# Masked graph attention over layer-normed ReLU features, with residual add

A Trainium2 kernel in raw Bass, and a series of changes to it. Each change is traced through the code, then its result is given.

The kernel normalises x into h in 16 chunks of 512 rows, splits the exponentiated scores into per-row `r_all` and per-column `g_all` and `q4`, and stores scaled h as `h_hi` and `h_lo`. ACT turns adjacency tiles into signs, PE transposes them, and the vector engine forms `W` as a maximum times the mask, which ACT and the vector engine split into `w_hi` and `w_lo` for PE to accumulate in `acc`. The first eight row blocks are swept in parts while later chunks are still being made, and their partial sums go through `stage` and the DRAM tensor `part`; the other eight blocks are done in one visit each. Each engine runs the same list of visits from `run`, and in each visit side work of the neighbouring visits is placed in numbered slots. Semaphore counts derived from the visit, step and chunk numbers order all buffers.

## The reference

~~~python
import numpy as np
import jax
import jax.numpy as jnp
def _softmax(x, axis=-1):
    return jax.nn.softmax(x, axis=axis)
def _gelu(x):
    return jax.nn.gelu(x, approximate=True)
def _silu(x):
    return jax.nn.silu(x)
def _sigmoid(x):
    return jax.nn.sigmoid(x)
def _layernorm(x, axis=-1, eps=1e-5):
    m = jnp.mean(x, axis=axis, keepdims=True)
    v = jnp.var(x, axis=axis, keepdims=True)
    return (x - m) / jnp.sqrt(v + eps)
def _scatter_add(tgt, idx, src, axis=0):
    return tgt.at[idx].add(src)
def _segment_sum(src, seg, n):
    return jax.ops.segment_sum(src, seg, n)
kernel_name = 'mk_adj_preln_d1_adj_256_915fe2'
def setup_inputs(seed: int = 0):
    np.random.seed(seed)
    _w = jnp.asarray
    def _rec_inputs():
        import jax
        import jax.numpy as jnp
        _gk = jax.random.key(seed)
        x = -0.0005207 + 1.001 * jax.random.normal(jax.random.fold_in(_gk, 1), (8192, 256), jnp.float32)
        _w = (1.0 + jnp.arange(8192, dtype=jnp.float32)) ** -0.5
        _w = _w / _w.mean()
        _pij = jnp.clip(0.00195312 * _w[:, None] * _w[None, :], 0.0, 1.0)
        _a = jax.random.uniform(jax.random.fold_in(_gk, 2), (8192, 8192)) < _pij
        adj = _a.astype(jnp.int32)
        return x, adj
    x, adj = _rec_inputs()
    def _L0_gnn_setup():
        import jax, jax.numpy as jnp
        import numpy as np
        N, D = (8192, 256)
        NEG_BIG = -9000000000000000.0
        key = jax.random.key(seed)
        k1, k2, k3 = jax.random.split(key, 3)
        h = jax.random.normal(k1, (N, D), dtype=jnp.float32)
        adj = jax.random.randint(k2, (N, N), 0, 2, dtype=jnp.int32)
        bound = np.sqrt(6.0 / (2 * D + 1)).astype(np.float32)
        a = jax.random.uniform(k3, (2 * D, 1), dtype=jnp.float32, minval=-bound, maxval=bound)
        return {'h': h, 'adj': adj, 'a': a}
    _L0_gnn_all = _L0_gnn_setup()
    _L0_gnn_in = {k: v for k, v in _L0_gnn_all.items() if k in ('a', )}
    del _L0_gnn_all
    return {
        "x": x,
        "adj": adj,
        "L0_gnn_a": _L0_gnn_in["a"],
    }
def reference(x, adj, L0_gnn_a):
    import jax
    import jax.numpy as jnp
    def _L0_gnn_ref(h, adj, a):
        import jax, jax.numpy as jnp
        import numpy as np
        N, D = (8192, 256)
        NEG_BIG = -9000000000000000.0
        d = h.shape[1]
        h1 = h @ a[:d]
        h2 = h @ a[d:]
        e = jax.nn.leaky_relu(h1 + h2.T, negative_slope=0.01)
        attention = jnp.where(adj > 0, e, NEG_BIG)
        attention = jax.nn.softmax(attention, axis=1)
        return attention @ h
    h = jnp.maximum(_layernorm(x, axis=-1), 0.0)
    x = x + _L0_gnn_ref(h, adj, L0_gnn_a)
    return x
_drawn_inputs = setup_inputs
def setup_inputs(seed=0):
    import zlib
    import numpy as np
    out = dict(_drawn_inputs(seed))
    spreads = {}
    factors = {}
    for name, (base, spread) in spreads.items():
        noise = np.random.default_rng([zlib.crc32(name.encode()), seed]).standard_normal(out[name].shape)
        drawn = base * np.exp(spread * noise) if base else spread * noise
        out[name] = jnp.asarray(drawn.astype(out[name].dtype))
    for name, factor in factors.items():
        out[name] = (out[name] * factor).astype(out[name].dtype)
    return out
~~~

## The kernel

This version passes the check below.

~~~python
import concourse.bass as bass
from concourse import mybir
from contextlib import ExitStack
from collections import namedtuple
Visit = namedtuple("Visit", "v n0 b c0 its prev pb f pa make made nxt head tail")
def masked_graph_attention(nc, x, adj, a, out):
    f32, f32r, i32, i8 = mybir.dt.float32, mybir.dt.float32r, mybir.dt.int32, mybir.dt.int8
    f8 = mybir.dt.float8e5
    ALU = mybir.AluOpType
    ACT = mybir.ActivationFunctionType
    ds = bass.ds
    P = 128
    N, D = x.shape
    G = 4
    BLK = P * G
    NB = N // BLK
    NT = N // P
    CI, PI = 2, 4
    NTOT = NB * NB // CI
    PAIR = 2 * BLK
    WC = D + 2
    HL, LL = 4, 2
    TAIL = 6
    EPS = 1e-5
    SLOPE = 0.01
    HEADROOM = 35.0
    Q = NB // 4
    SH = NB // 2
    NPART = 2 * SH
    NFIN = 2 * SH
    WIDE, REST = NB // CI, NB // CI // 2
    x_w = x.rearrange("(c p e) d -> c p e d", p=P, e=G)
    x_t = x.rearrange("(b t p) d -> b p t d", p=P, t=G)
    out_t = out.rearrange("(b t p) d -> b p t d", p=P, t=G)
    adj_v = adj.rearrange("(b t p) j -> b p t j", p=P, t=G)
    a_row = a.rearrange("k o -> o k")
    part = nc.dram_tensor("part_sums", (SH, P, G, WC), f32, kind="Internal").ap()
    r_dram = nc.dram_tensor("r_rows", (NB, BLK), f32, kind="Internal").ap()
    r_cols = r_dram.rearrange("c (p e) -> c p e", e=G)
    ctx = ExitStack()
    with ctx:
        def sb(name, shape, dt):
            return ctx.enter_context(nc.sbuf_tensor(name, shape, dt))
        def pb(name, shape, dt):
            return ctx.enter_context(nc.psum_tensor(name, shape, dt))
        def sem(name):
            return ctx.enter_context(nc.semaphore(name))
        h_hi = sb("h_hi", [P, NT, WC], f32r)
        h_lo = sb("h_lo", [P, NT, D], f32r)
        adj_in = sb("adj_in", [P, CI, G, BLK], i32)
        mask8 = sb("mask8", [P, CI, G, BLK], f8)
        x_last = adj_in[:, 0, 0:2, :].rearrange("p u j -> p (u j)").bitcast(f32).rearrange("p (e d) -> p e d", e=G)
        mask_words = mask8[:, :, :, :].rearrange("p c t j -> p (c t j)").bitcast(f32).rearrange(
            "p (c t w) -> p c t w", c=CI, t=G)
        W = sb("W", [P, 2, PAIR], f32)
        w_hi = sb("w_hi", [P, HL, PAIR], f32r)
        w_lo = sb("w_lo", [P, LL, PAIR], f32r)
        r_rep = sb("r_rep", [P, 2, BLK], f32)
        ident = sb("ident", [P, P], f32)
        ones = sb("ones", [P, P], f32)
        xb = sb("xb", [P, G, D], f32)
        xo = sb("xo", [P, G, WC], f32)
        hq = sb("hq", [P, G, D], f32)
        hb = sb("hb", [P, G, D], f32)
        stage = sb("stage", [P, G, WC], f32)
        hsum = sb("hsum", [P, D], f32)
        hmean, hshare = hb[:, 0, :], hb[:, 1, :]
        x_bufs = [xb[:, :, :], xo[:, :, 0:D]]
        h_bufs = [hb[:, :, :], stage[:, :, 0:D]]
        prior = xo[:, :, :]
        r_all = sb("r_all", [P, NT], f32)
        g_all = sb("g_all", [P, NT], f32)
        q4 = sb("q4", [P, CI, G], f32)
        bst = sb("bst", [P, CI, G, 6], f32)
        mv = sb("mv", [P, CI, G, 2], f32)
        rstd = sb("rstd", [P, CI, G], f32)
        nmean = sb("nmean", [P, G], f32)
        shift = sb("shift", [P, CI, G], f32)
        zeros = sb("zeros", [P, G], f32)
        mhalf = sb("mhalf", [P, G], f32)
        h12 = sb("h12", [P, CI, 2, G], f32)
        anorm = sb("anorm", [P, 2], f32)
        nshift = sb("nshift", [P, 2], f32)
        nn = sb("nn", [P, 1], f32)
        dsum = sb("dsum", [P, G], f32)
        eps = sb("eps", [P, G], f32)
        half = sb("half", [P, 2], f32)
        zrow = sb("zrow", [P, G], f32)
        den = sb("den", [P, G], f32)
        rinv = sb("rinv", [P, G], f32)
        acc = pb("acc", [P, G, 512], f32)
        T = pb("T", [P, CI, BLK], f32)
        T8 = T[:, :, :].rearrange("p c w -> p (c w)").bitcast(i8).rearrange("p (c i e) -> p c e i", c=CI, e=G)
        a_ps = pb("a_ps", [P, 2 * D], f32)
        hs_ps = pb("hs_ps", [P, 512], f32)
        hs_acc = hs_ps[:, 0:D]
        r_first = acc[:, G - 1, :]
        s_a = sem("a_loaded")
        s_aps = sem("a_in_psum")
        s_adj = [sem(f"adj_loaded{i}") for i in range(CI)]
        s_x = [sem("x_even_loaded"), sem("x_odd_loaded")]
        s_xres = sem("x_rows_of_block_loaded")
        s_xlast = sem("x_of_last_block_loaded")
        s_tail = sem("last_block_step")
        s_rd = sem("r_stored")
        s_rr = sem("r_rep_loaded")
        s_r0 = sem("r_rep_first_ready")
        s_lay = sem("r_first_laid_out")
        s_const = sem("constants_ready")
        s_pool = sem("pool_step")
        s_mask = sem("mask_ready")
        s_gate = sem("convert_gate")
        s_pgate = sem("scale_gate")
        s_lgate = sem("load_gate")
        s_hq = sem("h_scaled")
        s_vgate = sem("aggregate_gate")
        s_T = sem("mask_transposed")
        s_w = sem("w_ready")
        s_hi = sem("hi_ready")
        s_lo = sem("lo_ready")
        s_used = sem("pair_used")
        s_acc = sem("acc_done")
        s_free = sem("acc_evacuated")
        s_part = sem("part_stored")
        s_prior = sem("prior_part_loaded")
        s_add = sem("prior_part_added")
        s_den = sem("den_step")
        s_rinv = sem("rinv_ready")
        s_fin = sem("finish_step")
        s_y = sem("rows_normalised")
        s_o = sem("out_ready")
        s_out = sem("out_stored")
        s_bn = sem("bn_done")
        s_st = sem("stats_ready")
        s_rs = sem("rstd_ready")
        s_z = sem("normed_tiles")
        s_dot = sem("row_sums_done")
        s_ex = sem("exps_ready")
        s_hsum = sem("h_summed_by_tensor")
        s_hs = sem("h_summed_by_pool")
        s_hm = sem("h_total_ready")
        s_hh = sem("h_hi_ready")
        s_hl = sem("h_lo_ready")
        s_ns = sem("nshift_ready")
        s_mean = sem("h_mean_ready")
        block = ctx.enter_context(nc.Block())
        def run(eng, steps, h_made=None, h_summed=None):
            def visit(V):
                steps(V, V.n0, V.c0, True, False)
                if V.its > 2:
                    with eng.Fori(1, V.its - 1) as it:
                        steps(V, V.n0 + it, V.c0 + it * CI, False, False)
                steps(V, V.n0 + V.its - 1, V.c0 + (V.its - 1) * CI, False, True)
            def quarter(v, q, prev, make=False, made=False, nxt=None, head=False, turn=False):
                visit(Visit(v=v, n0=2 * v, b=v - SH * q, c0=Q * q, its=Q // CI, prev=prev,
                            pb=SH - 1 if turn else v - 1 - SH * q, f=None,
                            pa=v - SH - 1, make=v + 3 if make else None,
                            made=v + 2 if made else None, nxt=v + 1 - SH * q if nxt is None else nxt,
                            head=head, tail=False))
            def finals(m, prev):
                n0 = 2 * NPART + (REST + WIDE) * m
                visit(Visit(v=NPART + 2 * m, n0=n0, b=m, c0=NB // 2, its=REST, prev=prev, pb=m + SH - 1, f=2 * m - 1,
                            pa=SH - 1, make=None, made=None, nxt=m + SH,
                            head=False, tail=False))
                tail = isinstance(m, int) and m == SH - 1
                visit(Visit(v=NPART + 2 * m + 1, n0=n0 + REST, b=m + SH, c0=0, its=WIDE, prev="rest", pb=m, f=2 * m,
                            pa=SH + m, make=None, made=None, nxt=None if tail else m + 1,
                            head=False, tail=tail))
            quarter(0, 0, None, head=True)
            quarter(1, 0, "first", make=True)
            with eng.Fori(2, SH - 1) as v:
                quarter(v, 0, "first", make=True, made=True)
            quarter(SH - 1, 0, "first", make=True, made=True, nxt=0)
            quarter(SH, 1, "first", make=True, made=True, turn=True)
            with eng.Fori(SH + 1, NB - 3) as v:
                quarter(v, 1, "added", make=True, made=True)
            quarter(NB - 3, 1, "added", made=True)
            if h_made is not None:
                h_made()
            quarter(NB - 2, 1, "added")
            quarter(NB - 1, 1, "added", nxt=0)
            if h_summed is not None:
                h_summed()
            finals(0, "added")
            with eng.Fori(1, SH - 1) as m:
                finals(m, "full")
            finals(SH - 1, "full")
        @block.sync
        def _(sp):
            def load_x(c, parity, wait):
                if wait:
                    sp.wait_ge(s_z, G * (c - 1))
                sp.dma_start(x_bufs[parity], x_w[c]).then_inc(s_x[parity], 16)
            def load_more_x(c):
                sp.wait_ge(s_z, G * c)
                sp.sem_inc(s_lgate, 1)
                sp.dma_start(x_bufs[0], x_w[c]).then_inc(s_x[0], 16)
            def load_adj(b, c, n, kc, wait):
                if wait:
                    sp.wait_ge(s_mask, n * CI + kc - 1)
                    sp.sem_inc(s_lgate, 1)
                sp.dma_start(adj_in[:, kc, :, :], adj_v[b, :, :, ds(c * BLK, BLK)]).then_inc(s_adj[kc], 16)
            def load_r(V):
                if V.head:
                    sp.wait_ge(s_aps, 1)
                    sp.wait_ge(s_dot, 2 * G * Q + 2)
                    sp.wait_ge(s_rd, 16 * 2)
                else:
                    sp.wait_ge(s_rd, 16 * (V.nxt + 1))
                    sp.sem_inc(s_lgate, 1)
                    sp.wait_ge(s_w, PI * V.n0)
                    sp.sem_inc(s_lgate, 1)
                    sp.wait_ge(s_rr, 16 * V.v)
                sp.sem_inc(s_lgate, 1)
                sp.dma_start(r_rep[:, (V.v + 1) % 2, :], r_dram[ds(V.nxt, 1), :].partition_broadcast(P)).then_inc(
                    s_rr, 16)
            def steps(V, n, c, first, last):
                if V.head and first:
                    load_x(0, 0, False)
                    sp.dma_start(r_rep[:, 1, :], a_row.partition_broadcast(P)).then_inc(s_a, 16)
                    load_x(1, 1, False)
                for kc in range(CI):
                    if V.head and not first:
                        load_x(c + kc, kc, True)
                    load_adj(V.b, c + kc, n, kc, not (V.head and first))
                    if V.make is not None and first and kc == 0:
                        load_more_x(V.make)
                    if V.nxt is not None and last and kc == (1 if V.head else 0):
                        load_r(V)
            run(sp, steps)
            sp.wait_ge(s_mask, NTOT * CI - 1)
            sp.dma_start(x_last, x_t[NB - 1]).then_inc(s_xlast, 16)
            for t in range(G):
                sp.wait_ge(s_tail, TAIL * (t + 1))
                sp.dma_start(out_t[NB - 1][:, t, :], x_last[:, t, :]).then_inc(s_out, 16)
            sp.wait_ge(s_out, 16 * (NFIN - 1 + G))
        @block.gpsimd
        def _(pool):
            nc.gpsimd.memset(ident[:], 0.0).then_inc(s_pool, 1)
            nc.gpsimd.memset(ones[:], 1.0)
            nc.gpsimd.memset(mhalf[:], -0.5)
            nc.gpsimd.memset(half[:], 0.5)
            nc.gpsimd.memset(eps[:], EPS)
            nc.gpsimd.memset(zeros[:], 0.0)
            nc.gpsimd.memset(hsum[:], 0.0).then_inc(s_hs, 1)
            pool.wait_ge(s_pool, 1)
            nc.gpsimd.affine_select(out=ident[:], in_=ident[:], compare_op=ALU.not_equal, fill=1.0, base=0,
                                    pattern=[[-1, P]], channel_multiplier=1).then_inc(s_const, 1)
            pool.wait_ge(s_const, 1)
            pool.wait_ge(s_dot, 2)
            nc.gpsimd.tensor_tensor(nshift[:], anorm[:], half[:], ALU.pow).then_inc(s_pool, 1)
            pool.wait_ge(s_pool, 2)
            nc.gpsimd.tensor_scalar(anorm[:], nshift[:], -float(D) ** 0.5, HEADROOM,
                                    ALU.mult, ALU.add).then_inc(s_pool, 1)
            pool.wait_ge(s_pool, 3)
            nc.gpsimd.tensor_scalar(nn[:], anorm[:, 0:1], anorm[:, 1:2], 0.0, ALU.min, ALU.min).then_inc(s_ns, 1)
            def norm(c, parity):
                pool.wait_ge(s_st, c + 1)
                if not isinstance(c, int) or c > 1:
                    pool.wait_ge(s_z, G * (c - 1) if isinstance(c, int) and c < Q else G * c)
                nc.gpsimd.tensor_tensor(rstd[:, parity, :], mv[:, parity, :, 1], eps[:], ALU.add).then_inc(s_pool, 1)
                if not isinstance(c, int) or c > 0:
                    pool.wait_ge(s_rs, c)
                nc.gpsimd.tensor_tensor(nmean[:], zeros[:], mv[:, parity, :, 0], ALU.subtract)
                pool.wait_ge(s_pool, 2 * c + 4)
                nc.gpsimd.tensor_tensor(rstd[:, parity, :], rstd[:, parity, :], mhalf[:], ALU.pow).then_inc(s_pool, 1)
                pool.wait_ge(s_pool, 2 * c + 5)
                nc.gpsimd.tensor_tensor(shift[:, parity, :], nmean[:], rstd[:, parity, :], ALU.mult).then_inc(s_rs, 1)
            def scale_h(c, parity):
                h = h_bufs[parity]
                pool.wait_ge(s_z, G * (c + 1))
                pool.wait_ge(s_ex, c + 1)
                if not isinstance(c, int) or c > 0:
                    pool.wait_ge(s_hl, c)
                pool.sem_inc(s_pgate, 1)
                for e in range(G):
                    last = nc.gpsimd.tensor_scalar(hq[:, e, :], h[:, e, :], q4[:, parity, e:e + 1], 1.0,
                                                   ALU.mult, ALU.mult)
                last.then_inc(s_hq, 1)
            def sum_rows(c):
                for e in range(G):
                    pool.wait_ge(s_hs, G * (c - Q) + e + 1)
                    nc.gpsimd.tensor_tensor(hsum[:], hsum[:], hb[:, e, :], ALU.add).then_inc(s_hs, 1)
            def rest_h(c, parity):
                pool.wait_ge(s_hh, c + 1)
                pool.wait_ge(s_hq, c + 1)
                tiles = ds(G * c, G)
                nc.gpsimd.tensor_tensor(h_lo[:, tiles, 0:D], hq[:, :, :], h_hi[:, tiles, 0:D].bitcast(f32),
                                        ALU.subtract)
                nc.gpsimd.tensor_tensor(h_hi[:, tiles, D + 1:WC],
                                        q4[:, parity, :].rearrange("p (e o) -> p e o", o=1),
                                        h_hi[:, tiles, D:D + 1].bitcast(f32), ALU.subtract).then_inc(s_hl, 1)
            def add_prior(V):
                pool.wait_ge(s_prior, 16 * (V.pa + 1))
                pool.wait_ge(s_free, G * V.v)
                nc.gpsimd.tensor_tensor(stage[:, :, :], stage[:, :, :], prior, ALU.add).then_inc(s_add, 1)
            def finish(f, t):
                i = G * f + t
                if t == 0:
                    pool.wait_ge(s_xres, 16 * (f + 1))
                pool.wait_ge(s_y, i + 1)
                nc.gpsimd.tensor_tensor(xb[:, t, :], xb[:, t, :], stage[:, t, 0:D], ALU.add).then_inc(s_fin, 1)
                pool.wait_ge(s_fin, i + 1)
                nc.gpsimd.tensor_tensor(xb[:, t, :], xb[:, t, :], hshare, ALU.add).then_inc(s_o, 1)
            def steps(V, n, c, first, last):
                if V.head and first:
                    norm(0, 0)
                    norm(1, 1)
                    scale_h(0, 0)
                    rest_h(0, 0)
                if V.head:
                    for kc in range(CI):
                        if c + kc + 2 < Q:
                            norm(c + kc + 2, kc)
                        if c + kc + 1 < Q:
                            scale_h(c + kc + 1, (kc + 1) % CI)
                            rest_h(c + kc + 1, (kc + 1) % CI)
                if V.made is not None and first:
                    scale_h(V.made, 0)
                    sum_rows(V.made)
                if V.prev in ("added", "rest") and first:
                    add_prior(V)
                if V.make is not None and first:
                    norm(V.make, 0)
                if V.made is not None and first:
                    rest_h(V.made, 0)
                if V.prev in ("full", "rest") and last:
                    for t in range(G):
                        finish(V.f, t)
            run(pool, steps)
        @block.scalar
        def _(act):
            def h_rows(c, parity, tiles):
                h = h_bufs[parity]
                xs = x_bufs[parity]
                if 0 in tiles:
                    act.wait_ge(s_rs, c + 1)
                    if isinstance(c, int) and c < Q:
                        if c > 1:
                            act.wait_ge(s_hl, c - 1)
                            act.wait_ge(s_hsum, c - 1)
                    else:
                        act.wait_ge(s_hl, c)
                        if isinstance(c, int) and c == Q:
                            act.wait_ge(s_hsum, Q)
                for e in tiles:
                    nc.scalar.activation(h[:, e, :], xs[:, e, :], ACT.Relu, bias=shift[:, parity, e:e + 1],
                                         scale=rstd[:, parity, e:e + 1]).then_inc(s_z, 1)
            def exps(c, parity):
                k = ds(G * c, G)
                act.wait_ge(s_dot, 2 * G * (c + 1) + 2)
                if isinstance(c, int) and c < Q:
                    if c == 0:
                        act.wait_ge(s_ns, 1)
                    if c > 1:
                        act.wait_ge(s_hl, c - 1)
                else:
                    act.wait_ge(s_hl, c)
                nc.scalar.activation(r_all[:, k], h12[:, parity, 0, :], ACT.Exp, bias=nn[:], scale=1.0 - SLOPE)
                nc.scalar.activation(g_all[:, k], h12[:, parity, 1, :], ACT.Exp, bias=nn[:], scale=SLOPE - 1.0)
                nc.scalar.activation(q4[:, parity, :], h12[:, parity, 1, :], ACT.Exp, bias=nn[:]).then_inc(s_ex, 1)
            def store_r(c):
                act.wait_ge(s_ex, c + 1)
                if not isinstance(c, int) or c > 0:
                    act.wait_ge(s_rd, 16 * c)
                act.dma_start(r_cols[c], r_all[:, ds(G * c, G)]).then_inc(s_rd, 16)
            def round_h(c, parity, tiles):
                h = h_bufs[parity]
                if 0 in tiles:
                    act.wait_ge(s_z, G * (c + 1))
                    act.wait_ge(s_ex, c + 1)
                for e in tiles:
                    nc.scalar.activation(h_hi[:, ds(G * c + e, 1), 0:D], h[:, e:e + 1, :], ACT.Copy,
                                         scale=q4[:, parity, e:e + 1])
                if G - 1 in tiles:
                    nc.scalar.activation(h_hi[:, ds(G * c, G), D:D + 1],
                                         q4[:, parity, :].rearrange("p (e o) -> p e o", o=1), ACT.Copy).then_inc(s_hh, 1)
            def convert(n, kc, wait):
                act.wait_ge(s_adj[kc], 16 * (n + 1))
                if wait:
                    act.wait_ge(s_T, n * CI + kc - 1)
                act.sem_inc(s_gate, 1)
                nc.scalar.activation(mask8[:, kc, :, :].rearrange("p t j -> p (t j)"),
                                     adj_in[:, kc, :, :].rearrange("p t j -> p (t j)"),
                                     ACT.Sign, bias=mhalf[:, 0:1], scale=1.0, saturate=False).then_inc(s_mask, 1)
            def round_w(g, k, wait):
                act.wait_ge(s_w, g + 1)
                if wait:
                    act.wait_ge(s_used, g + 1 - HL)
                nc.scalar.activation(w_hi[:, k % HL, :], W[:, k % 2, :], ACT.Relu).then_inc(s_hi, 1)
            def evacuate(V):
                if V.prev in ("first", "added"):
                    if isinstance(V.v, int) and V.v == 1:
                        act.wait_ge(s_hl, Q)
                        act.wait_ge(s_hsum, Q)
                    else:
                        act.wait_ge(s_part, 16 * (V.v - 1))
                elif isinstance(V.f, int) and V.f == 0:
                    act.wait_ge(s_part, 16 * NPART)
                else:
                    act.wait_ge(s_o, G * V.f)
                for t in range(G):
                    if t < G - 1:
                        act.wait_ge(s_acc, (G - 1) * (V.v - 1) + t + 1)
                    else:
                        act.wait_ge(s_used, PI * V.n0)
                    nc.scalar.activation(stage[:, t, :], acc[:, t, 0:WC], ACT.Copy).then_inc(s_free, 1)
            def store_part(V):
                if V.prev == "first":
                    act.wait_ge(s_free, G * V.v)
                    act.dma_start(part[V.pb], stage[:, :, :]).then_inc(s_part, 16)
                else:
                    act.wait_ge(s_add, V.pa + 1)
                    act.dma_start(part[V.pb], stage[:, :, :]).then_inc(s_part, 16)
            def load_prior(V):
                if isinstance(V.pa, int) and V.pa == 0:
                    act.wait_ge(s_z, G * Q)
                else:
                    act.wait_ge(s_add, V.pa)
                act.wait_ge(s_part, 16 * (V.pa + 1))
                act.dma_start(prior, part[V.pb]).then_inc(s_prior, 16)
            def load_x_again(V):
                if isinstance(V.f, int) and V.f == 0:
                    act.wait_ge(s_z, G * NB)
                else:
                    act.wait_ge(s_out, 16 * V.f)
                act.dma_start(xb[:, :, :], x_t[V.pb]).then_inc(s_xres, 16)
            def normalise(f, t):
                i = G * f + t
                if t == 0:
                    act.wait_ge(s_rinv, f + 1)
                if not isinstance(f, int) or i > 0:
                    act.wait_ge(s_o, i)
                nc.scalar.activation(stage[:, t, 0:D], stage[:, t, 0:D], ACT.Copy, scale=rinv[:, t:t + 1])
                nc.scalar.activation(hshare, hmean, ACT.Copy, scale=zrow[:, t:t + 1]).then_inc(s_y, 1)
            def store_out(V):
                act.wait_ge(s_o, G * (V.f + 1))
                act.dma_start(out_t[V.pb], xb[:, :, :]).then_inc(s_out, 16)
            def start_step(V, c, k):
                kc = k // 2
                if k % 2 == 0 and c + 2 < Q:
                    h_rows(c + 2, kc, range(G))
                if k % 2 == 1 and c + 1 < Q:
                    exps(c + 1, (kc + 1) % CI)
                    round_h(c + 1, (kc + 1) % CI, range(G))
                    store_r(c + 1)
            def side_work(V, k):
                if V.made is not None:
                    if k == 0:
                        round_h(V.made, 0, [0, 1])
                    if k == 2:
                        round_h(V.made, 0, [2, 3])
                        store_r(V.made)
                if V.prev is not None:
                    if k == 1:
                        evacuate(V)
                if V.make is not None:
                    if k == 3:
                        h_rows(V.make, 0, [0, 1])
                    if k == 4:
                        h_rows(V.make, 0, [2, 3])
                    if k == 7:
                        exps(V.make, 0)
                if V.prev in ("first", "added") and k == 4:
                    store_part(V)
                if V.prev in ("added", "rest") and k == 0:
                    load_prior(V)
                if V.prev in ("full", "rest"):
                    if k == 2:
                        load_x_again(V)
                    if k == 4:
                        normalise(V.f, 0)
                    if k == 5:
                        normalise(V.f, 1)
                    if k == 6:
                        normalise(V.f, 2)
                        normalise(V.f, 3)
                    if k == 7:
                        store_out(V)
            def steps(V, n, c, first, last):
                if V.head and first:
                    act.wait_ge(s_a, 16)
                    nc.scalar.activation(a_ps[:, :], r_rep[:, 1, :], ACT.Copy).then_inc(s_aps, 1)
                    act.wait_ge(s_const, 1)
                    convert(0, 0, False)
                    h_rows(0, 0, range(G))
                    h_rows(1, 1, range(G))
                    exps(0, 0)
                    act.wait_ge(s_lay, 1)
                    nc.scalar.activation(r_rep[:, 0, :], r_first, ACT.Copy).then_inc(s_r0, 1)
                    round_h(0, 0, range(G))
                    store_r(0)
                for k in range(PI):
                    kc = k // 2
                    if k % 2 == 0 and not (V.tail and last and kc == 1):
                        convert(n + (kc + 1) // CI, (kc + 1) % CI, not (V.head and first and kc == 0))
                    round_w(n * PI + k, k, not (V.head and first))
                    if V.head:
                        start_step(V, c + kc, k)
                    if first:
                        side_work(V, k)
                    if last:
                        side_work(V, PI + k)
            def mean():
                act.wait_ge(s_hm, 1)
                act.wait_ge(s_hl, NB)
                nc.scalar.activation(hmean, hs_acc, ACT.Copy, scale=1.0 / N).then_inc(s_mean, 1)
            run(act, steps, h_summed=mean)
        @block.vector
        def _(dve):
            def stats(c, parity, loaded, tiles):
                xs = x_bufs[parity]
                if 0 in tiles:
                    dve.wait_ge(s_x[parity], 16 * loaded)
                    if not isinstance(c, int) or c > 1:
                        dve.wait_ge(s_rs, c - 1 if isinstance(c, int) and c < Q else c)
                for e in tiles:
                    last = nc.vector.bn_stats(bst[:, parity, e, :], xs[:, e, :])
                if G - 1 in tiles:
                    last.then_inc(s_bn, 1)
                    dve.wait_ge(s_bn, c + 1)
                    dve.sem_inc(s_vgate, 1)
                    for e in range(G):
                        last = nc.vector.bn_aggr(mv[:, parity, e, :], bst[:, parity, e, :])
                    last.then_inc(s_st, 1)
            def scores(c, parity, tiles):
                h = h_bufs[parity]
                early = isinstance(c, int) and c < Q
                out = [r_rep[:, 1, 0:D], r_rep[:, 1, D:2 * D]] if early else [xo[:, 0, 0:D], xo[:, 1, 0:D]]
                if 0 in tiles:
                    if early:
                        if c > 1:
                            dve.wait_ge(s_ex, c - 1)
                    else:
                        dve.wait_ge(s_ex, c)
                for e in tiles:
                    dve.wait_ge(s_z, G * c + e + 1)
                    for j in range(2):
                        dve.wait_ge(s_dot, 2 * G * c + 2 * e + j + 1)
                        nc.vector.scalar_tensor_tensor(out[j], h[:, e, :], 1.0, a_ps[:, j * D:(j + 1) * D],
                                                       ALU.mult, ALU.mult, accum_out=h12[:, parity, j, e:e + 1]
                                                       ).then_inc(s_dot, 1)
            def weights(V, c, c_tot, g, k, wait):
                dve.wait_ge(s_T, c_tot + 1)
                if wait:
                    dve.wait_ge(s_lo, g - 1)
                for u in range(2):
                    e = 2 * (k % 2) + u
                    last = nc.vector.scalar_tensor_tensor(W[:, k % 2, u * BLK:(u + 1) * BLK], r_rep[:, V.v % 2, :],
                                                          g_all[:, ds(G * c + e, 1)], T8[:, k // 2, e, :],
                                                          ALU.max, ALU.mult)
                last.then_inc(s_w, 1)
            def subtract(g, k, wait):
                dve.wait_ge(s_hi, g + 1)
                if wait:
                    dve.wait_ge(s_used, g + 1 - LL)
                nc.vector.scalar_tensor_tensor(w_lo[:, k % LL, :], W[:, k % 2, :], 0.0, w_hi[:, k % HL, :].bitcast(f32),
                                               ALU.max, ALU.subtract).then_inc(s_lo, 1)
            def denominators(V):
                if V.prev == "rest":
                    dve.wait_ge(s_add, V.pa + 1)
                else:
                    dve.wait_ge(s_free, G * V.v)
                f = V.f
                if not isinstance(f, int) or f > 0:
                    dve.wait_ge(s_y, G * f)
                nc.vector.tensor_tensor(dsum[:], stage[:, :, D], stage[:, :, D + 1], ALU.add).then_inc(s_den, 1)
                dve.wait_ge(s_den, 3 * f + 1)
                nc.vector.tensor_scalar(zrow[:], dsum[:], 0.0, None, ALU.is_equal).then_inc(s_den, 1)
                dve.wait_ge(s_den, 3 * f + 2)
                nc.vector.tensor_tensor(den[:], zrow[:], dsum[:], ALU.add).then_inc(s_den, 1)
                dve.wait_ge(s_den, 3 * f + 3)
                nc.vector.reciprocal(rinv[:], den[:]).then_inc(s_rinv, 1)
            dve.wait_ge(s_a, 16)
            for j in range(2):
                nc.vector.scalar_tensor_tensor(stage[:, j, 0:D], r_rep[:, 1, j * D:(j + 1) * D], 1.0,
                                               r_rep[:, 1, j * D:(j + 1) * D], ALU.mult, ALU.mult,
                                               accum_out=anorm[:, j:j + 1]).then_inc(s_dot, 1)
            stats(0, 0, 1, range(G))
            stats(1, 1, 1, range(G))
            dve.wait_ge(s_aps, 1)
            scores(0, 0, range(G))
            dve.wait_ge(s_r0, 1)
            def side_work(V, k):
                if V.make is not None:
                    if k == 1:
                        stats(V.make, 0, V.make - 1, [0, 1])
                    if k == 2:
                        stats(V.make, 0, V.make - 1, [2, 3])
                    if k >= 4:
                        scores(V.make, 0, [k - 4])
                if V.prev in ("full", "rest") and k == 4:
                    denominators(V)
            def steps(V, n, c, first, last):
                if first and not V.head:
                    dve.wait_ge(s_rr, 16 * V.v)
                for k in range(PI):
                    kc = k // 2
                    g = n * PI + k
                    if V.head:
                        m = c + kc
                        dve.wait_ge(s_ex, m + 1)
                        weights(V, m, n * CI + kc, g, k, not (first and k < 2))
                        if k % 2 == 0 and m + 2 < Q:
                            stats(m + 2, kc, m // 2 + 2, range(G))
                        if m + 1 < Q:
                            scores(m + 1, (kc + 1) % CI, [0, 1] if k % 2 == 0 else [2, 3])
                        subtract(g, k, not (first and k < LL))
                    else:
                        if not (isinstance(V.v, int) and V.v == 1 and first and k < 2):
                            subtract(g - 2, (k + 2) % 4, True)
                        if first:
                            side_work(V, k)
                        if last:
                            side_work(V, PI + k)
                        weights(V, c + kc, n * CI + kc, g, k, True)
            run(dve, steps)
            for k in range(2, 4):
                subtract(NTOT * PI - 4 + k, k, True)
            dve.wait_ge(s_xlast, 16)
            dve.wait_ge(s_mean, 1)
            dve.wait_ge(s_y, G * (NFIN - 1))
            for t in range(G):
                if t < G - 1:
                    dve.wait_ge(s_acc, (G - 1) * (NPART + NFIN - 1) + t + 1)
                else:
                    dve.wait_ge(s_used, NTOT * PI)
                col = slice(t, t + 1)
                nc.vector.tensor_scalar(dsum[:, col], acc[:, t, D:D + 1], acc[:, t, D + 1:WC], None,
                                        ALU.add).then_inc(s_tail, 1)
                dve.wait_ge(s_tail, TAIL * t + 1)
                nc.vector.tensor_scalar(zrow[:, col], dsum[:, col], 0.0, None, ALU.is_equal).then_inc(s_tail, 1)
                dve.wait_ge(s_tail, TAIL * t + 2)
                nc.vector.tensor_tensor(den[:, col], zrow[:, col], dsum[:, col], ALU.add).then_inc(s_tail, 1)
                nc.vector.scalar_tensor_tensor(x_last[:, t, :], hmean, zrow[:, col], x_last[:, t, :],
                                               ALU.mult, ALU.add).then_inc(s_tail, 1)
                dve.wait_ge(s_tail, TAIL * t + 4)
                nc.vector.reciprocal(rinv[:, col], den[:, col]).then_inc(s_tail, 1)
                dve.wait_ge(s_tail, TAIL * t + 5)
                nc.vector.scalar_tensor_tensor(x_last[:, t, :], acc[:, t, 0:D], rinv[:, col], x_last[:, t, :],
                                               ALU.mult, ALU.add).then_inc(s_tail, 1)
        @block.tensor
        def _(pe):
            pe.wait_ge(s_const, 1)
            def transpose_mask(n, kc, wait):
                g = n * CI + kc
                pe.wait_ge(s_mask, g + 1)
                if wait:
                    pe.wait_ge(s_w, 2 * (g - 1))
                for t in range(G):
                    last = nc.tensor.transpose(T[:, kc, t * P:(t + 1) * P], mask_words[:, kc, t, :], ident[:])
                last.then_inc(s_T, 1)
            def lay_out_first_r():
                pe.wait_ge(s_ex, 1)
                cells = r_first.rearrange("p (q e) -> p e q", e=G)
                for e in range(G):
                    last = nc.tensor.transpose(cells[:, e, :], r_all[:, e:e + 1].to_broadcast([P, P]), ident[:])
                last.then_inc(s_lay, 1)
            def sum_h(c, parity):
                h = h_bufs[parity]
                pe.wait_ge(s_z, G * (c + 1))
                for e in range(G):
                    last = nc.tensor.matmul(hs_acc, ones[:], h[:, e, :], start=c == 0 and e == 0,
                                            stop=False, skip_group_check=True)
                last.then_inc(s_hsum, 1)
            def add_row_sums():
                pe.wait_ge(s_hs, G * (NB - Q) + 1)
                nc.tensor.matmul(hs_acc, ones[:], hsum[:], start=False, stop=True,
                                 skip_group_check=True).then_inc(s_hm, 1)
            def products(V, c, g, k, start, stop):
                pe.wait_ge(s_hi, g + 1)
                pe.wait_ge(s_lo, g + 1)
                for t in range(G):
                    if start and not V.head:
                        pe.wait_ge(s_free, G * (V.v - 1) + t + 1)
                    for u in range(2):
                        tile = G * c + 2 * (k % 2) + u
                        cols = slice(u * BLK + t * P, u * BLK + (t + 1) * P)
                        rhs_hi = h_hi[:, ds(tile, 1), :].rearrange("p o w -> p (o w)")
                        rhs_lo = h_lo[:, ds(tile, 1), :].rearrange("p o w -> p (o w)")
                        nc.tensor.matmul(acc[:, t, 0:WC], w_hi[:, k % HL, cols], rhs_hi,
                                         start=start and u == 0, stop=False)
                        nc.tensor.matmul(acc[:, t, 0:D], w_hi[:, k % HL, cols], rhs_lo, start=False, stop=False)
                        last = nc.tensor.matmul(acc[:, t, 0:WC], w_lo[:, k % LL, cols], rhs_hi,
                                                start=False, stop=stop and u == 1)
                    if stop and t < G - 1:
                        last.then_inc(s_acc, 1)
                last.then_inc(s_used, 1)
            def steps(V, n, c, first, last):
                if V.head and first:
                    transpose_mask(0, 0, False)
                    lay_out_first_r()
                    sum_h(0, 0)
                    transpose_mask(0, 1, False)
                    sum_h(1, 1)
                if first and not V.head:
                    pe.wait_ge(s_hl, V.c0 + V.its * CI)
                for k in range(PI):
                    kc = k // 2
                    if V.head:
                        pe.wait_ge(s_hl, c + kc + 1)
                    products(V, c + kc, n * PI + k, k, first and k == 0, last and k == PI - 1)
                    if k % 2 == 0 and not (V.tail and last):
                        transpose_mask(n + 1, kc, True)
                    if V.head and k % 2 == 1 and c + kc + 2 < Q:
                        sum_h(c + kc + 2, kc)
            run(pe, steps, h_made=add_row_sums)
_INS = ['x', 'adj', 'L0_gnn_a']
def kernel(**inputs):
    import numpy as _np
    import concourse.bacc as _bacc
    from concourse import mybir as _mybir
    from concourse.bass_utils import run_bass_kernel_spmd as _run
    nc = _bacc.Bacc("TRN2", target_bir_lowering=False, num_devices=1)
    arrays, args = {}, []
    for name in _INS:
        v = _np.ascontiguousarray(inputs[name])
        arrays[f"in_{name}_dram"] = v
        args.append(nc.dram_tensor(f"in_{name}_dram", v.shape, _mybir.dt.from_np(v.dtype), kind="ExternalInput").ap())
    shape = inputs["x"].shape
    args.append(nc.dram_tensor("out_dram", shape, _mybir.dt.from_np(_np.dtype("float32")), kind="ExternalOutput").ap())
    masked_graph_attention(nc, *args)
    r = _run(nc, [arrays], core_ids=[0])
    return r.results[0]["out_dram"]
~~~

## The check

Each version is built for the chip and then run in the instruction-level simulator with its race detector on. The run must end, and the outputs must be finite and agree with the reference within bounds. A version can fail by a data race (a PSUM bank conflict among them), a semaphore race, a deadlock, NaN or inf, wrong values, a read of memory that it has not written, or a refusal by the build. The simulator fills memory that was never written with NaN and refuses most reads of bytes that still belong to an earlier tile.

## Change 1, to the kernel above

~~~diff
--- before.py
+++ after.py
@@ -2,7 +2,7 @@
 from concourse import mybir
 from contextlib import ExitStack
 from collections import namedtuple
-Visit = namedtuple("Visit", "v n0 b c0 its prev pb f pa make made nxt head tail")
+Visit = namedtuple("Visit", "v n0 b c0 full prev pb f pa make made nxt head tail")
 def masked_graph_attention(nc, x, adj, a, out):
     f32, f32r, i32, i8 = mybir.dt.float32, mybir.dt.float32r, mybir.dt.int32, mybir.dt.int8
     f8 = mybir.dt.float8e5
@@ -26,9 +26,9 @@
     HEADROOM = 35.0
     Q = NB // 4
     SH = NB // 2
-    NPART = 2 * SH
+    NPART = 3 * SH
     NFIN = 2 * SH
-    WIDE, REST = NB // CI, NB // CI // 2
+    WIDE = NB // CI
     x_w = x.rearrange("(c p e) d -> c p e d", p=P, e=G)
     x_t = x.rearrange("(b t p) d -> b p t d", p=P, t=G)
     out_t = out.rearrange("(b t p) d -> b p t d", p=P, t=G)
@@ -146,25 +146,28 @@
         block = ctx.enter_context(nc.Block())
         def run(eng, steps, h_made=None, h_summed=None):
             def visit(V):
-                steps(V, V.n0, V.c0, True, False)
-                if V.its > 2:
-                    with eng.Fori(1, V.its - 1) as it:
-                        steps(V, V.n0 + it, V.c0 + it * CI, False, False)
-                steps(V, V.n0 + V.its - 1, V.c0 + (V.its - 1) * CI, False, True)
+                if V.full:
+                    steps(V, V.n0, 0, True, False)
+                    with eng.Fori(1, WIDE - 1) as it:
+                        steps(V, V.n0 + it, it * CI, False, False)
+                    steps(V, V.n0 + WIDE - 1, NB - CI, False, True)
+                else:
+                    steps(V, V.n0, V.c0, True, False)
+                    steps(V, V.n0 + 1, V.c0 + CI, False, True)
             def quarter(v, q, prev, make=False, made=False, nxt=None, head=False, turn=False):
-                visit(Visit(v=v, n0=2 * v, b=v - SH * q, c0=Q * q, its=Q // CI, prev=prev,
+                visit(Visit(v=v, n0=2 * v, b=v - SH * q, c0=Q * q, full=False, prev=prev,
                             pb=SH - 1 if turn else v - 1 - SH * q, f=None,
                             pa=v - SH - 1, make=v + 3 if make else None,
                             made=v + 2 if made else None, nxt=v + 1 - SH * q if nxt is None else nxt,
                             head=head, tail=False))
             def finals(m, prev):
-                n0 = 2 * NPART + (REST + WIDE) * m
-                visit(Visit(v=NPART + 2 * m, n0=n0, b=m, c0=NB // 2, its=REST, prev=prev, pb=m + SH - 1, f=2 * m - 1,
-                            pa=SH - 1, make=None, made=None, nxt=m + SH,
+                n0 = 2 * NPART + (2 + WIDE) * m
+                visit(Visit(v=NPART + 2 * m, n0=n0, b=m, c0=NB - Q, full=False, prev=prev, pb=m + SH - 1, f=2 * m - 1,
+                            pa=2 * SH - 1, make=None, made=None, nxt=m + SH,
                             head=False, tail=False))
                 tail = isinstance(m, int) and m == SH - 1
-                visit(Visit(v=NPART + 2 * m + 1, n0=n0 + REST, b=m + SH, c0=0, its=WIDE, prev="rest", pb=m, f=2 * m,
-                            pa=SH + m, make=None, made=None, nxt=None if tail else m + 1,
+                visit(Visit(v=NPART + 2 * m + 1, n0=n0 + 2, b=m + SH, c0=0, full=True, prev="rest", pb=m, f=2 * m,
+                            pa=2 * SH + m, make=None, made=None, nxt=None if tail else m + 1,
                             head=False, tail=tail))
             quarter(0, 0, None, head=True)
             quarter(1, 0, "first", make=True)
@@ -181,6 +184,10 @@
             quarter(NB - 1, 1, "added", nxt=0)
             if h_summed is not None:
                 h_summed()
+            quarter(2 * SH, 2, "added", turn=True)
+            with eng.Fori(2 * SH + 1, NPART - 1) as v:
+                quarter(v, 2, "added")
+            quarter(NPART - 1, 2, "added", nxt=0)
             finals(0, "added")
             with eng.Fori(1, SH - 1) as m:
                 finals(m, "full")
@@ -693,8 +700,8 @@
                     sum_h(0, 0)
                     transpose_mask(0, 1, False)
                     sum_h(1, 1)
-                if first and not V.head:
-                    pe.wait_ge(s_hl, V.c0 + V.its * CI)
+                if first and not V.head and not V.full:
+                    pe.wait_ge(s_hl, V.c0 + Q)
                 for k in range(PI):
                     kc = k // 2
                     if V.head:
~~~

The change adds a third sweep of quarter visits over the first `SH` row blocks, shortens each block's closing visit to two steps, and replaces `its` with a `full` flag. Two things are to be checked: whether `pa`, `pb` and `NPART` keep the `s_part`, `s_prior` and `s_add` counts matched to each `part` row's latest store, and whether PE's `s_hl` waits cover every chunk of `h_hi` and `h_lo` read.

Each visit evacuates the one before it, so visits 1 to 24 make 24 stores, store s going to `part` row s mod 8. `NPART` is 24, and `16 * NPART` = 384 is their total. `pa` runs 0 to 15 over visits 9 to 24, and `2 * SH + m` continues it from 16 to 23; `pb` equals `pa` mod 8 in every case. `evacuate` waits for `16 * (V.v - 1)`, so one store is in flight at a time, and `load_prior`'s `16 * (V.pa + 1)` covers store `pa`, the latest to that row. `s_prior` and `s_add` rise once per such visit, and a row is stored again only after `s_add` reaches `V.pa + 1`. The counts stay matched.

`pe.wait_ge(s_hl, V.c0 + Q)` asks for 4, 8, 12 and, with `c0` = 12, for 16, while the visit reads chunks `c0` to `c0` + 3. `rest_h` adds one per chunk in order, chunk 15 in visit 13. Full visits carry no wait, but the first is visit 25, behind visit 24's wait for 16 in PE's own stream. Every chunk read is covered.

Verdict: it passes the check.

Result: the version passed the check.

## Change 2, on top of change 1

~~~diff
--- before.py
+++ after.py
@@ -2,7 +2,7 @@
 from concourse import mybir
 from contextlib import ExitStack
 from collections import namedtuple
-Visit = namedtuple("Visit", "v n0 b c0 full prev pb f pa make made nxt head tail")
+Visit = namedtuple("Visit", "v n0 b c0 full prev pb f pa make phase made nxt head tail")
 def masked_graph_attention(nc, x, adj, a, out):
     f32, f32r, i32, i8 = mybir.dt.float32, mybir.dt.float32r, mybir.dt.int32, mybir.dt.int8
     f8 = mybir.dt.float8e5
@@ -154,40 +154,42 @@
                 else:
                     steps(V, V.n0, V.c0, True, False)
                     steps(V, V.n0 + 1, V.c0 + CI, False, True)
-            def quarter(v, q, prev, make=False, made=False, nxt=None, head=False, turn=False):
+            def quarter(v, q, prev, make=None, phase=None, made=None, nxt=None, head=False, turn=False):
                 visit(Visit(v=v, n0=2 * v, b=v - SH * q, c0=Q * q, full=False, prev=prev,
                             pb=SH - 1 if turn else v - 1 - SH * q, f=None,
-                            pa=v - SH - 1, make=v + 3 if make else None,
-                            made=v + 2 if made else None, nxt=v + 1 - SH * q if nxt is None else nxt,
+                            pa=v - SH - 1, make=make, phase=phase, made=made,
+                            nxt=v + 1 - SH * q if nxt is None else nxt,
                             head=head, tail=False))
             def finals(m, prev):
                 n0 = 2 * NPART + (2 + WIDE) * m
                 visit(Visit(v=NPART + 2 * m, n0=n0, b=m, c0=NB - Q, full=False, prev=prev, pb=m + SH - 1, f=2 * m - 1,
-                            pa=2 * SH - 1, make=None, made=None, nxt=m + SH,
+                            pa=2 * SH - 1, make=None, phase=None, made=None, nxt=m + SH,
                             head=False, tail=False))
                 tail = isinstance(m, int) and m == SH - 1
                 visit(Visit(v=NPART + 2 * m + 1, n0=n0 + 2, b=m + SH, c0=0, full=True, prev="rest", pb=m, f=2 * m,
-                            pa=2 * SH + m, make=None, made=None, nxt=None if tail else m + 1,
+                            pa=2 * SH + m, make=None, phase=None, made=None, nxt=None if tail else m + 1,
                             head=False, tail=tail))
+            def two(j, q1, q2, prev1, prev2, nxt=None):
+                quarter(5 + 2 * j, q1, prev1, make=SH + j, phase="early", made=SH - 1 + j, nxt=nxt)
+                quarter(6 + 2 * j, q2, prev2, make=SH + j, phase="late", turn=q2 != q1)
             quarter(0, 0, None, head=True)
-            quarter(1, 0, "first", make=True)
-            with eng.Fori(2, SH - 1) as v:
-                quarter(v, 0, "first", make=True, made=True)
-            quarter(SH - 1, 0, "first", make=True, made=True, nxt=0)
-            quarter(SH, 1, "first", make=True, made=True, turn=True)
-            with eng.Fori(SH + 1, NB - 3) as v:
-                quarter(v, 1, "added", make=True, made=True)
-            quarter(NB - 3, 1, "added", made=True)
+            quarter(1, 0, "first", make=Q, phase="whole")
+            with eng.Fori(2, 5) as v:
+                quarter(v, 0, "first", make=v + 3, phase="whole", made=v + 2)
+            two(0, 0, 0, "first", "first")
+            two(1, 0, 1, "first", "first", nxt=0)
+            with eng.Fori(2, 5) as j:
+                two(j, 1, 1, "added", "added")
+            two(5, 1, 2, "added", "added", nxt=0)
+            with eng.Fori(6, 8) as j:
+                two(j, 2, 2, "added", "added")
+            quarter(21, 2, "added", made=NB - 1)
             if h_made is not None:
                 h_made()
-            quarter(NB - 2, 1, "added")
-            quarter(NB - 1, 1, "added", nxt=0)
+            quarter(22, 2, "added")
+            quarter(23, 2, "added", nxt=0)
             if h_summed is not None:
                 h_summed()
-            quarter(2 * SH, 2, "added", turn=True)
-            with eng.Fori(2 * SH + 1, NPART - 1) as v:
-                quarter(v, 2, "added")
-            quarter(NPART - 1, 2, "added", nxt=0)
             finals(0, "added")
             with eng.Fori(1, SH - 1) as m:
                 finals(m, "full")
@@ -230,7 +232,7 @@
                     if V.head and not first:
                         load_x(c + kc, kc, True)
                     load_adj(V.b, c + kc, n, kc, not (V.head and first))
-                    if V.make is not None and first and kc == 0:
+                    if V.phase in ("early", "whole") and first and kc == 0:
                         load_more_x(V.make)
                     if V.nxt is not None and last and kc == (1 if V.head else 0):
                         load_r(V)
@@ -327,7 +329,7 @@
                     sum_rows(V.made)
                 if V.prev in ("added", "rest") and first:
                     add_prior(V)
-                if V.make is not None and first:
+                if V.phase in ("early", "whole") and first:
                     norm(V.make, 0)
                 if V.made is not None and first:
                     rest_h(V.made, 0)
@@ -461,13 +463,18 @@
                 if V.prev is not None:
                     if k == 1:
                         evacuate(V)
-                if V.make is not None:
+                if V.phase == "whole":
                     if k == 3:
                         h_rows(V.make, 0, [0, 1])
                     if k == 4:
                         h_rows(V.make, 0, [2, 3])
+                if V.phase == "early":
+                    if k == 6:
+                        h_rows(V.make, 0, [0, 1])
                     if k == 7:
-                        exps(V.make, 0)
+                        h_rows(V.make, 0, [2, 3])
+                if V.phase in ("whole", "late") and k == 7:
+                    exps(V.make, 0)
                 if V.prev in ("first", "added") and k == 4:
                     store_part(V)
                 if V.prev in ("added", "rest") and k == 0:
@@ -589,13 +596,17 @@
             scores(0, 0, range(G))
             dve.wait_ge(s_r0, 1)
             def side_work(V, k):
-                if V.make is not None:
+                if V.phase == "whole":
                     if k == 1:
                         stats(V.make, 0, V.make - 1, [0, 1])
                     if k == 2:
                         stats(V.make, 0, V.make - 1, [2, 3])
                     if k >= 4:
                         scores(V.make, 0, [k - 4])
+                if V.phase == "early" and 1 <= k <= 4:
+                    stats(V.make, 0, V.make - 1, [k - 1])
+                if V.phase == "late" and k >= 4:
+                    scores(V.make, 0, [k - 4])
                 if V.prev in ("full", "rest") and k == 4:
                     denominators(V)
             def steps(V, n, c, first, last):
~~~

Making chunks `SH` and up is spread over two visits, with `stats`, `norm` and `h_rows` in the "early" visit and `scores` and `exps` in the "late" one. Two things are to be checked: whether each chunk's `h_hi`, `h_lo` and `r_dram` rows are ready before the visit that reads them, and whether `scores` in a late visit writes `xo` only after `add_prior` has read `prior`.

Chunk 7 + j gets its `rest_h` and `store_r` in visit 5 + 2j, and chunk 15 in visit 21. PE asks for `s_hl` at 8 in visit 8, 12 in visit 16 and 16 in visit 24; chunks 7, 11 and 15 are finished in visits 5, 13 and 21. Row 7 of `r_dram` is stored in visit 5 and loaded in visit 6, and row 8 is stored in visit 7 for visit 25. These rows are ready in time.

Visit 10 is the first late visit with `prev` "added": `make` = 10, `pa` = 1. ACT loads `prior`, which is all of `xo`, and Pool's `add_prior` reads it after `s_free` reaches 40. `norm(10, 0)` and `h_rows(10, ...)` ran in visit 9, so the `s_z` >= 41 that `scores` awaits in slot 4 precedes this `add_prior`. Its other waits, `s_ex` >= 10 and `s_dot`, say nothing of this `add_prior`, and `subtract(82)` reaches back only to ACT's slot 2 and to PE's `products` for g = 80, neither of which awaits it. ACT's own wait for `s_add` stands in slot 4, after `round_w(84, ...)`. So `scores` writes `xo[:, 0, 0:D]` with no order against Pool's read of it, and products can replace block 1's partial sums.

Verdict: it fails with a data race.

Result: the version failed with a data race.

~~~text
RaceCondition: Single-core race (core 0)
WRITE(xo) without proper synchronization with prior op READ(xo) which is Pool instruction #146, but this WRITE is only synchronized with Pool instructions through #145.
Prior Instruction I-1347 :  PL TensorTensor wait:S[acc_evacuated]>=R[Pool_tmp_1344] out=[dt.float32@stage_set:[[1032, 128], [1, 1032]]] in=[dt.float32@stage_set:[[1032, 128], [1, 1032]], dt.float32@xo_set:[[1032, 128], [1, 1032]]] op=AluOpType.add  update:S[prior_part_added]++1
[cut]
~~~

## Change 3, on top of change 1

~~~diff
--- before.py
+++ after.py
@@ -2,7 +2,7 @@
 from concourse import mybir
 from contextlib import ExitStack
 from collections import namedtuple
-Visit = namedtuple("Visit", "v n0 b c0 full prev pb f pa make made nxt head tail")
+Visit = namedtuple("Visit", "v n0 b c0 full prev pb f pa make phase made nxt head tail")
 def masked_graph_attention(nc, x, adj, a, out):
     f32, f32r, i32, i8 = mybir.dt.float32, mybir.dt.float32r, mybir.dt.int32, mybir.dt.int8
     f8 = mybir.dt.float8e5
@@ -154,40 +154,42 @@
                 else:
                     steps(V, V.n0, V.c0, True, False)
                     steps(V, V.n0 + 1, V.c0 + CI, False, True)
-            def quarter(v, q, prev, make=False, made=False, nxt=None, head=False, turn=False):
+            def quarter(v, q, prev, make=None, phase=None, made=None, nxt=None, head=False, turn=False):
                 visit(Visit(v=v, n0=2 * v, b=v - SH * q, c0=Q * q, full=False, prev=prev,
                             pb=SH - 1 if turn else v - 1 - SH * q, f=None,
-                            pa=v - SH - 1, make=v + 3 if make else None,
-                            made=v + 2 if made else None, nxt=v + 1 - SH * q if nxt is None else nxt,
+                            pa=v - SH - 1, make=make, phase=phase, made=made,
+                            nxt=v + 1 - SH * q if nxt is None else nxt,
                             head=head, tail=False))
             def finals(m, prev):
                 n0 = 2 * NPART + (2 + WIDE) * m
                 visit(Visit(v=NPART + 2 * m, n0=n0, b=m, c0=NB - Q, full=False, prev=prev, pb=m + SH - 1, f=2 * m - 1,
-                            pa=2 * SH - 1, make=None, made=None, nxt=m + SH,
+                            pa=2 * SH - 1, make=None, phase=None, made=None, nxt=m + SH,
                             head=False, tail=False))
                 tail = isinstance(m, int) and m == SH - 1
                 visit(Visit(v=NPART + 2 * m + 1, n0=n0 + 2, b=m + SH, c0=0, full=True, prev="rest", pb=m, f=2 * m,
-                            pa=2 * SH + m, make=None, made=None, nxt=None if tail else m + 1,
+                            pa=2 * SH + m, make=None, phase=None, made=None, nxt=None if tail else m + 1,
                             head=False, tail=tail))
+            def two(j, q1, q2, prev1, prev2, nxt=None):
+                quarter(5 + 2 * j, q1, prev1, make=SH + j, phase="early", made=SH - 1 + j, nxt=nxt)
+                quarter(6 + 2 * j, q2, prev2, make=SH + j, phase="late", turn=q2 != q1)
             quarter(0, 0, None, head=True)
-            quarter(1, 0, "first", make=True)
-            with eng.Fori(2, SH - 1) as v:
-                quarter(v, 0, "first", make=True, made=True)
-            quarter(SH - 1, 0, "first", make=True, made=True, nxt=0)
-            quarter(SH, 1, "first", make=True, made=True, turn=True)
-            with eng.Fori(SH + 1, NB - 3) as v:
-                quarter(v, 1, "added", make=True, made=True)
-            quarter(NB - 3, 1, "added", made=True)
+            quarter(1, 0, "first", make=Q, phase="whole")
+            with eng.Fori(2, 5) as v:
+                quarter(v, 0, "first", make=v + 3, phase="whole", made=v + 2)
+            two(0, 0, 0, "first", "first")
+            two(1, 0, 1, "first", "first", nxt=0)
+            with eng.Fori(2, 5) as j:
+                two(j, 1, 1, "added", "added")
+            two(5, 1, 2, "added", "added", nxt=0)
+            with eng.Fori(6, 8) as j:
+                two(j, 2, 2, "added", "added")
+            quarter(21, 2, "added", made=NB - 1)
             if h_made is not None:
                 h_made()
-            quarter(NB - 2, 1, "added")
-            quarter(NB - 1, 1, "added", nxt=0)
+            quarter(22, 2, "added")
+            quarter(23, 2, "added", nxt=0)
             if h_summed is not None:
                 h_summed()
-            quarter(2 * SH, 2, "added", turn=True)
-            with eng.Fori(2 * SH + 1, NPART - 1) as v:
-                quarter(v, 2, "added")
-            quarter(NPART - 1, 2, "added", nxt=0)
             finals(0, "added")
             with eng.Fori(1, SH - 1) as m:
                 finals(m, "full")
@@ -230,7 +232,7 @@
                     if V.head and not first:
                         load_x(c + kc, kc, True)
                     load_adj(V.b, c + kc, n, kc, not (V.head and first))
-                    if V.make is not None and first and kc == 0:
+                    if V.phase in ("early", "whole") and first and kc == 0:
                         load_more_x(V.make)
                     if V.nxt is not None and last and kc == (1 if V.head else 0):
                         load_r(V)
@@ -327,7 +329,7 @@
                     sum_rows(V.made)
                 if V.prev in ("added", "rest") and first:
                     add_prior(V)
-                if V.make is not None and first:
+                if V.phase in ("early", "whole") and first:
                     norm(V.make, 0)
                 if V.made is not None and first:
                     rest_h(V.made, 0)
@@ -461,13 +463,18 @@
                 if V.prev is not None:
                     if k == 1:
                         evacuate(V)
-                if V.make is not None:
+                if V.phase == "whole":
                     if k == 3:
                         h_rows(V.make, 0, [0, 1])
                     if k == 4:
                         h_rows(V.make, 0, [2, 3])
+                if V.phase == "early":
+                    if k == 6:
+                        h_rows(V.make, 0, [0, 1])
                     if k == 7:
-                        exps(V.make, 0)
+                        h_rows(V.make, 0, [2, 3])
+                if V.phase in ("whole", "late") and k == 7:
+                    exps(V.make, 0)
                 if V.prev in ("first", "added") and k == 4:
                     store_part(V)
                 if V.prev in ("added", "rest") and k == 0:
@@ -589,13 +596,19 @@
             scores(0, 0, range(G))
             dve.wait_ge(s_r0, 1)
             def side_work(V, k):
-                if V.make is not None:
+                if V.phase == "whole":
                     if k == 1:
                         stats(V.make, 0, V.make - 1, [0, 1])
                     if k == 2:
                         stats(V.make, 0, V.make - 1, [2, 3])
                     if k >= 4:
                         scores(V.make, 0, [k - 4])
+                if V.phase == "early" and 1 <= k <= 4:
+                    stats(V.make, 0, V.make - 1, [k - 1])
+                if V.phase == "late" and k >= 4:
+                    if k == 4 and V.prev == "added":
+                        dve.wait_ge(s_add, V.pa + 1)
+                    scores(V.make, 0, [k - 4])
                 if V.prev in ("full", "rest") and k == 4:
                     denominators(V)
             def steps(V, n, c, first, last):
~~~

Making chunks `SH` and up is spread over "early" and "late" visits, and late `scores` in "added" visits first wait on `s_add` for `V.pa + 1`. Two things are to be checked: whether that `s_add` count is reached without vector work queued behind the wait, and whether `norm`, `rest_h` and `h_rows` in an early visit keep `hb` and `q4` intact until their last reader.

The wait stands in slot 4 of a late visit v, after the vector engine has issued `weights` through 4*n0 + 3 and `subtract` through 4*n0 + 2. `add_prior` needs `load_prior` from ACT's slot 0 and `evacuate` from its slot 1. Those slots' `round_w` calls need `s_w` up to 4*n0 + 2, and PE's last products of the earlier visit need `s_lo` = 4*n0, given by slot 1's `subtract`. A late visit has `made` None, so `add_prior` is Pool's first work in it. `pa` counts the "added" visits from 0 without a gap, visit 10 having 1, so `V.pa + 1` is reached from work already issued.

In an early visit let `make` be c and `made` c - 1. `scores(c - 1)` was awaited by `exps(c - 1)` on ACT through `s_dot`. `scale_h` and `sum_rows` precede `rest_h(c - 1)` on Pool, and `rest_h` awaits `round_h` through `s_hh`. `h_rows(c)` writes `hb` in slots 6 and 7 after `act.wait_ge(s_hl, c)`, which is that `rest_h`. `norm` writes only `rstd`, `nmean` and `shift`. `q4` is rewritten by `exps(c)` in the late visit, also after `s_hl` >= c. Both buffers outlive their readers.

Verdict: it passes the check.

Result: the version passed the check.
